# A change to a kernel

A Trainium2 kernel in raw Bass. Each change is traced through the code before it is run; then its result is given, and at the end why.

## The inputs

The reference program's inputs, by name, type and shape:

~~~text
x: float32 [16, 256, 512]
ctx_2048: float32 [16, 256, 512]
L0_attn_Wq: float32 [512, 1024]
L0_attn_Wk: float32 [512, 256]
L0_attn_Wv: float32 [512, 256]
L0_attn_Wo: float32 [1024, 512]
L0_attn_lambda_q1: float32 [32]
L0_attn_lambda_k1: float32 [32]
L0_attn_lambda_q2: float32 [32]
L0_attn_lambda_k2: float32 [32]
L0_attn_gn_w: float32 [1024]
L0_attn_gn_b: float32 [1024]
L0_xattn_QW: float32 [256, 256]
L0_xattn_Qb: float32 [256]
L0_xattn_KW: float32 [256, 256]
L0_xattn_Kb: float32 [256]
L0_xattn_VW: float32 [256, 256]
L0_xattn_Vb: float32 [256]
L0_ffn_router_w: float32 [64, 512]
L0_ffn_w1: float32 [64, 192, 512]
L0_ffn_v1: float32 [64, 192, 512]
L0_ffn_w2: float32 [64, 192, 512]
~~~

## The kernel

This version passes the check below. Parts that the changes do not touch are left out, as marked.

~~~python
import math
from contextlib import ExitStack
import numpy as np
import concourse.bass as bass
from concourse import mybir
FP32 = mybir.dt.float32
BF16 = mybir.dt.bfloat16
I32 = mybir.dt.int32
ALU = mybir.AluOpType
ACT = mybir.ActivationFunctionType
AX = mybir.AxisListType
P = 128
B, T, D = 16, 256, 512
H, KV, DH = 16, 4, 32
TT = T // P
KC = D // P
HD = 2 * DH
# ... lines 18 to 20 left out
ROPE_PARTS = [(0, 512), (512, 512), (1024, 256)]
BANK = 512
EXPERTS, TOPK, FF, CAP = 64, 8, 192, 64
TOKENS = B * T
ROW = D + EXPERTS
PAIRS = EXPERTS // 2
# ... lines 27 to 36 left out
        before = dict(before)
# ... lines 38 to 67 left out
class Round:
# ... lines 69 to 71 left out
        self.before = [dict(u) for u in used[0]]
# ... lines 73 to 85 left out
    def first(self, stage):
# ... lines 87 to 92 left out
def build(nc, x, ctx, wqkv, wo, wx, wr, cols, tabs, w13, w2, out, table):
    with ExitStack() as stack:
        psum = stack.enter_context(nc.psum_tensor("psum", [P, 8, BANK], FP32))
        keys = stack.enter_context(nc.sbuf_tensor("keys", [P, B * P], FP32))
        tab = stack.enter_context(nc.sbuf_tensor("tab", [P, TAB], FP32))
        with ExitStack() as st:
            attention(nc, st, psum, x, ctx, wqkv, wo, wx, wr, cols, tabs, out, table, keys, tab)
        with ExitStack() as st:
            experts(nc, st, psum, w13, w2, out, table, keys, tab)
def alone(eng):
    eng.nop(nofuse=True)
def attention(nc, st, psum, x, ctx, wqkv, wo, wx, wr, cols, tabs, out, table, keys, tab):
    def sb(name, shape, dt=FP32):
        return st.enter_context(nc.sbuf_tensor(name, shape, dt))
    def sem(name):
        return st.enter_context(nc.semaphore(name))
    wqkv_sb = sb("wqkv_sb", [P, KC, NQKV])
    wo_sb = sb("wo_sb", [P, UNITS, D])
    wx_sb = sb("wx_sb", [P, 3, TT, T])
    wr_sb = sb("wr_sb", [P, KC, EXPERTS])
    col = sb("col", [P, COLS])
    ident = tab[:, IDENT:IDENT + P]
# ... lines 115 to 120 left out
    xt, ct, xn, xn2 = (sb(n, [P, TT, D]) for n in ("xt", "ct", "xn", "xn2"))
    xnT = sb("xnT", [P, KC, T])
# ... lines 123 to 132 left out
    x1 = sb("x1", [P, TT, D])
    qx, kx, vx = sb("qx", [P, 2, D]), sb("kx", [P, 2, D]), sb("vx", [P, 4, T])
    pr, prT = sb("pr", [P, 4, D]), sb("prT", [P, 4, D])
    row = sb("row", [P, TT, ROW])
    rT = sb("rT", [P, KC, T])
# ... lines 138 to 144 left out
    prob, rest, chosen, pexp, keyed = (sb(n, [P, TT, EXPERTS]) for n in ("prob", "rest", "chosen", "pexp", "keyed"))
    top = sb("top", [P, TT, TOPK])
    loaded = sem("loaded")
    made = sem("made")
    zeroed = sem("zeroed")
    lam_exp = sem("lam_exp")
    x_in, ctx_in, x1_load = sem("x_in"), sem("ctx_in"), sem("x1_load")
    full = [sem(f"bank{n}_full") for n in range(8)]
    free = [sem(f"bank{n}_free") for n in range(8)]
    stats, ve_in, rooted, normed = ([sem(f"{n}_{m}") for m in ("first", "later")]
                                    for n in ("stats", "ve_in", "rooted", "normed"))
    k_roped, rope_sum = sem("k_roped"), sem("rope_sum")
    v_in = sem("v_in")
    max_in, diff_in = sem("max_in"), sem("diff_in")
    gstat, groot, gdone = sem("gstat"), sem("groot"), sem("gdone")
    xmax, xnorm = sem("xmax"), sem("xnorm")
    row_in, rmax_in = sem("row_in"), sem("rmax_in")
    out_done, row_done = sem("out_done"), sem("row_done")
    step = [None] + [sem(f"step{n}") for n in range(1, 5)]
# ... lines 164 to 174 left out
    def rounds(fori, body):
        for r in range(-1, 2):
            body(r, ROUNDS[r])
        with fori(2, B - 1) as r:
# ... lines 179 to 184 left out
    def _(sp):
        def rows_of(a, i):
            return a[bass.ds(i * T, T), :].rearrange("(t p) d -> p t d", p=P)
        sp.dma_start(tab[:, :], tabs).then_inc(loaded, 16)
        sp.dma_start(xt[:, :, :], rows_of(x, 0)).then_inc(x_in, 16)
        for dst, src in ((col[:, :], cols), (wqkv_sb[:, :, :], wqkv), (wx_sb[:, :, :, :], wx),
                         (wo_sb[:, :, :], wo), (wr_sb[:, :, :], wr)):
            sp.dma_start(dst, src).then_inc(loaded, 16)
        sp.dma_start(ct[:, :, :], rows_of(ctx, 0)).then_inc(ctx_in, 16)
        def body(r, rd, more=True):
            score, turns, sums = rd.at(r)
            if 3 in rd.stages:
                b = r - 1
                if not rd.first(3):
                    sp.wait_ge(out_done, 16 * b)
                    alone(sp)
                    sp.wait_ge(normed[1], 2 * TT * b)
                    alone(sp)
                sp.dma_start(x1[:, :, :], rows_of(x, b)).then_inc(x1_load, 16)
            if 1 in rd.stages and more:
                sp.wait_ge(normed[0], TT * (r + 2))
                alone(sp)
                sp.dma_start(xt[:, :, :], rows_of(x, r + 2)).then_inc(x_in, 16)
            if 3 in rd.stages and 2 in rd.stages:
                bank, turn = sums["vx1"]
                sp.wait_ge(full[bank], turn)
                alone(sp)
                sp.dma_start(ct[:, :, :], rows_of(ctx, r)).then_inc(ctx_in, 16)
            if 4 in rd.stages:
                sp.wait_ge(row_in, r - 1)
                alone(sp)
                sp.dma_start(rows_of(table, r - 2), row[:, :, :]).then_inc(row_done, 16)
            if 3 in rd.stages:
                emptied(sp, sums, "h1")
                alone(sp)
                sp.dma_start(rows_of(out, r - 1), x1[:, :, :]).then_inc(out_done, 16)
        for r in range(-1, 2):
            body(r, ROUNDS[r])
        with nc.sync.Fori(2, B - 2) as r:
            body(r, ROUNDS["loop"])
        body(B - 2, ROUNDS["loop"], more=False)
        for r in range(B - 1, B + 2):
            body(r, ROUNDS[r])
        sp.wait_ge(out_done, 16 * B)
        sp.wait_ge(row_done, 16 * B)
    @block.gpsimd
    def _(pool):
# ... lines 232 to 234 left out
        def body(r, rd):
            score, turns, sums = rd.at(r)
            s1, s2, s3 = (n in rd.stages for n in (1, 2, 3))
            def root(later, b, n):
                k, per = 2 * later + n, (2 * TT if later else TT)
                pool.wait_ge(stats[later], b * per + (n + 1))
                alone(pool)
                nc.gpsimd.tensor_scalar(ve[:, k:k + 1], mv[:, k, 1:2], EPS, None, ALU.add).then_inc(ve_in[later], 1)
                pool.wait_ge(ve_in[later], b * per + (n + 1))
                nc.gpsimd.tensor_tensor(rstd[:, k:k + 1], ve[:, k:k + 1], half[:, 0:1], ALU.pow).then_inc(rooted[later], 1)
            def rope(k):
                lo, n = ROPE_PARTS[k % 3]
# ... lines 247 to 250 left out
                nc.gpsimd.tensor_tensor(qk[:, k // 3, lo:lo + n], rope1[:, k % 2, 0:n], rope2[:, k % 2, 0:n],
                                        ALU.add).then_inc(rope_sum, 1)
# ... lines 253 to 267 left out
            if s1:
# ... lines 269 to 272 left out
                alone(pool)
                nc.gpsimd.tensor_copy(v[:, :, :], v_next[:, :, :]).then_inc(v_in, 1)
        rounds(nc.gpsimd.Fori, body)
    @block.scalar
    def _(act):
        act.wait_ge(zeroed, 2)
        act.wait_ge(made, 3)
        nc.scalar.activation(lam[:, :], dots[:, :], ACT.Exp).then_inc(lam_exp, 1)
        def body(r, rd):
            score, turns, sums = rd.at(r)
            s1, s2, s3, s4 = (n in rd.stages for n in (1, 2, 3, 4))
            def exponentials(j):
                act.wait_ge(max_in, r * UNITS + (j + 1))
                for t in range(TT):
                    for q in range(4):
                        bank, _ = score[f"s{j}" + ("A" if t == 0 else "BC"[q // 2])]
                        lo, n = (q * P, P) if t == 0 else (q % 2 * T, T)
                        k = 4 * t + q
                        ins = nc.scalar.activation(ex[:, j % 2, q, t * P:t * P + n], psum[:, bank, lo:lo + n], ACT.Exp,
                                                   bias=nm[:, j % 2, k:k + 1], scale=SCALE,
                                                   accum_out=den[:, j % 2, k:k + 1])
                        if q == 3 or (t == 1 and q == 1):
                            ins.then_inc(free[bank], 1)
            def turned(j):
                for h in range(2):
                    ps, freed = filled(act, turns, f"dT{j}{h}")
                    nc.scalar.copy(diffT[:, j % 2, h, :], ps[:, 0:3 * P]).then_inc(freed, 1)
# ... lines 300 to 304 left out
            def value(t):
                ps, freed = filled(act, sums, f"kv{t}")
                act.wait_ge(k_roped, (r + 1) * TT + (t + 1))
                nc.scalar.copy(v_next[:, t, :], ps[:, 256:512]).then_inc(freed, 1)
            def halves(ring, name, dst):
                ps, freed = filled(act, ring, name)
                nc.scalar.copy(dst, ps.rearrange("p (a b) -> p a b", a=dst.shape[1])).then_inc(freed, 1)
            def biased(name, n, bias):
                ps, freed = filled(act, sums, name)
                dst = kx if name[0] == "k" else qx
                nc.scalar.activation(dst[:, n, :], ps, ACT.Identity, bias=col[:, bias + n:bias + n + 1]).then_inc(freed, 1)
# ... lines 316 to 328 left out
            if s4:
                for t in range(TT):
                    act.wait_ge(rmax_in, (r - 2) * TT + (t + 1))
                    bank, _ = sums[f"route{t}"]
                    nc.scalar.activation(pexp[:, t, :], psum[:, bank, 0:EXPERTS], ACT.Exp, bias=rnm[:, t:t + 1],
                                         scale=1.0, accum_out=rden1[:, t:t + 1]).then_inc(free[bank], 1)
            unit(5)
            if s3:
                for q in range(4):
                    act.wait_ge(xmax, (r - 1) * 4 + (q + 1))
                    bank, _ = score[f"x{q}"]
                    nc.scalar.activation(pr[:, q, :], psum[:, bank, :], ACT.Exp, bias=nmx[:, q:q + 1], scale=1.0,
# ... lines 341 to 351 left out
            if s1:
                value(1)
                ps, freed = filled(act, turns, "kT")
                for q in range(4):
                    rows = slice(DH * q, DH * q + DH)
                    ins = nc.scalar.copy(kz[rows, :, q, :], ps[rows, :].rearrange("p (a b) -> p a b", a=2))
                ins.then_inc(freed, 1)
                for n in range(4):
                    halves(turns, f"qT{n}", qT[:, 2 * n:2 * n + 2, :])
        rounds(nc.scalar.Fori, body)
    @block.vector
    def _(dve):
        vec = nc.vector
        dve.wait_ge(loaded, 16 * 6)
        vec.tensor_tensor(prod[:, 0, :], col[:, LAM:LAM + DH], col[:, LAM + DH:LAM + 2 * DH], ALU.mult)
        vec.tensor_tensor(prod[:, 1, :], col[:, LAM + 2 * DH:LAM + 3 * DH], col[:, LAM + 3 * DH:LAM + 4 * DH],
                          ALU.mult).then_inc(made, 1)
        vec.tensor_scalar(gnw[:, :], col[:, GW:GW + UNITS], 1.0 - LAMBDA_INIT, None, ALU.mult)
        vec.tensor_scalar(gnb[:, :], col[:, GB:GB + UNITS], 1.0 - LAMBDA_INIT, None, ALU.mult)
        vec.tensor_copy(ident_b[:, :], ident)
        vec.tensor_copy(tri_b[:, :, :], tab[:, TRI:TRI + 4 * P].rearrange("p (a b) -> p a b", a=4)).then_inc(made, 1)
        dve.wait_ge(made, 2)
        vec.tensor_reduce(dots[:, :], prod[:, :, :], AX.X, ALU.add).then_inc(made, 1)
        vec.tensor_copy(keycol[:, :], tab[:, KEY0:KEY0 + TT]).then_inc(made, 1)
        dve.wait_ge(lam_exp, 1)
        vec.scalar_tensor_tensor(out=neglam[:, :], in0=lam[:, 1:2], scalar=LAMBDA_INIT, in1=lam[:, 0:1],
                                 op0=ALU.subtract, op1=ALU.subtract).then_inc(made, 1)
        dve.wait_ge(made, 5)
        dve.wait_ge(zeroed, 2)
        def body(r, rd):
# ... lines 382 to 385 left out
            def after(stage, ins):
                steps[stage] += 1
                ins.then_inc(step[stage], 1)
                dve.wait_ge(step[stage], batch[stage] * STEPS[stage] + steps[stage])
            def measure(later, n, src):
                k = 2 * later + n
                after(3 if later else 1, vec.bn_stats(st6[:, k, :], src))
                alone(dve)
                vec.bn_aggr(mv[:, k, :], st6[:, k, :]).then_inc(stats[later], 1)
            def normalise(later, n, src, dst):
                k, per = 2 * later + n, (2 * TT if later else TT)
                dve.wait_ge(rooted[later], batch[3 if later else 1] * per + (n + 1))
                vec.tensor_scalar(dst, src, mv[:, k, 0:1], rstd[:, k:k + 1], ALU.subtract, ALU.mult).then_inc(normed[later], 1)
            def halves(ring, name, dst):
                ps, freed = filled(dve, ring, name)
                vec.tensor_copy(dst, ps.rearrange("p (a b) -> p a b", a=dst.shape[1])).then_inc(freed, 1)
            def rope(k):
# ... lines 403 to 408 left out
                src = ps[:, 0:n].rearrange("p (g d) -> p g d", d=DH)
# ... lines 410 to 413 left out
                vec.tensor_tensor(b[:, :, 0:h], src[:, :, h:DH], sin[:, 0:h].unsqueeze(1).broadcast_to([P, g, h]), ALU.mult)
                vec.tensor_tensor(b[:, :, h:DH], src[:, :, 0:h], sin[:, h:DH].unsqueeze(1).broadcast_to([P, g, h]), ALU.mult)
                ins = vec.tensor_tensor(a, src, cos.unsqueeze(1).broadcast_to([P, g, DH]), ALU.mult)
                ins.then_inc(freed if part < 2 else k_roped, 1)
            def maxima(j):
                for part, at in zip("ABC", (0, 4, 6)):
                    ps, _ = filled(dve, score, f"s{j}{part}")
                    n = 4 if part == "A" else 2
                    ins = vec.tensor_reduce(mx[:, j % 2, at:at + n], ps.rearrange("p (a b) -> p a b", a=n), AX.X, ALU.max)
                after(2, ins)
                vec.tensor_scalar(nm[:, j % 2, :], mx[:, j % 2, :], -SCALE, None, ALU.mult).then_inc(max_in, 1)
            def difference(j):
# ... lines 426 to 428 left out
                after(2, vec.reciprocal(rden[:, j % 2, :], den[:, j % 2, :]))
                d = den[:, j % 2, :].rearrange("p (a i) -> p a i", i=2)
                rd_ = rden[:, j % 2, :].rearrange("p (a i) -> p a i", i=2)
                after(2, vec.scalar_tensor_tensor(out=cmul[:, j % 2, :], in0=rd_[:, :, 1], scalar=neglam[:, 0:1],
                                                  in1=d[:, :, 0], op0=ALU.mult, op1=ALU.mult))
                for t in range(TT):
                    for h in range(2):
                        s = slice(t * P, P + 2 * t * P)
                        ins = vec.scalar_tensor_tensor(out=diff[:, j % 2, h, s], in0=ex[:, j % 2, 2 * h + 1, s],
                                                       scalar=cmul[:, j % 2, 2 * t + h:2 * t + h + 1],
                                                       in1=ex[:, j % 2, 2 * h, s], op0=ALU.mult, op1=ALU.add)
                ins.then_inc(diff_in, 1)
            def scaled(j):
                ps, freed = filled(dve, sums, f"pv{j}")
                r1 = rden[:, j % 2, :].rearrange("p (a i) -> p a i", i=2)[:, :, 0:1].broadcast_to([P, 4, HD])
                vec.tensor_tensor(osc[:, j % 2, :, :].rearrange("p t (h d) -> p (t h) d", h=2),
                                  ps[:, 0:T].rearrange("p (a d) -> p a d", d=HD), r1, ALU.mult).then_inc(freed, 1)
# ... lines 446 to 462 left out
            def residual(t):
# ... lines 464 to 466 left out
                vec.tensor_tensor(x1[:, t, :], x1[:, t, :], ps, ALU.add).then_inc(freed, 1)
                emptied(dve, sums, f"wo{t}")
                measure(1, t, x1[:, t, :])
            def choose():
                emptied(dve, sums, "route0")
                emptied(dve, sums, "route1")
                after(4, vec.reciprocal(rr[:, :], rden1[:, :]))
                vec.tensor_scalar(prob[:, 0, :], pexp[:, 0, :], rr[:, 0:1], None, ALU.mult)
                after(4, vec.tensor_scalar(prob[:, 1, :], pexp[:, 1, :], rr[:, 1:2], None, ALU.mult))
                alone(dve)
                vec.max(top[:, 0, :], prob[:, 0, :])
                after(4, vec.max(top[:, 1, :], prob[:, 1, :]))
                after(4, vec.tensor_reduce(s8[:, :], top[:, :, :], AX.X, ALU.add))
                vec.reciprocal(r8[:, :], s8[:, :])
# ... lines 481 to 483 left out
                for t in range(TT):
                    vec.tensor_scalar(keyed[:, t, :], chosen[:, t, :], keycol[:, t:t + 1], None, ALU.mult)
                    ins = vec.scalar_tensor_tensor(out=row[:, t, D:ROW], in0=prob[:, t, :], scalar=r8[:, t:t + 1],
                                                   in1=chosen[:, t, :], op0=ALU.mult, op1=ALU.mult)
                ins.then_inc(row_in, 1)
# ... lines 489 to 517 left out
            def gap4():
                if s4:
                    for t in range(TT):
                        ps, _ = filled(dve, sums, f"route{t}")
                        after(4, vec.tensor_reduce(rmx[:, t:t + 1], ps[:, 0:EXPERTS], AX.X, ALU.max))
                        vec.tensor_scalar(rnm[:, t:t + 1], rmx[:, t:t + 1], -1.0, None, ALU.mult).then_inc(rmax_in, 1)
            def gap5():
                if s3:
                    for q in range(4):
                        ps, _ = filled(dve, score, f"x{q}")
                        after(3, vec.tensor_reduce(mxx[:, q:q + 1], ps, AX.X, ALU.max))
                        vec.tensor_scalar(nmx[:, q:q + 1], mxx[:, q:q + 1], -1.0, None, ALU.mult).then_inc(xmax, 1)
# ... lines 530 to 532 left out
            def gap6():
                if s3:
                    for q in range(4):
                        emptied(dve, score, f"x{q}")
                    after(3, vec.reciprocal(rdenx[:, :], denx[:, :]))
                    for q in range(4):
                        vec.tensor_scalar(pr[:, q, :], pr[:, q, :], rdenx[:, q:q + 1], None, ALU.mult).then_inc(xnorm, 1)
# ... lines 540 to 546 left out
            def gap8():
                if s1:
                    rope(5)
                if s4:
                    ps, freed = filled(dve, turns, "keyT")
                    after(4, vec.tensor_scalar(keycol[:, :], keycol[:, :], -1.0, None, ALU.add))
                    alone(dve)
                    vec.tensor_copy(keys[:, bass.ds((r - 2) * P, P)], ps[:, 0:P]).then_inc(freed, 1)
                if s3:
                    for t in range(TT):
                        ps, freed = filled(dve, sums, f"h{t}")
                        vec.scalar_tensor_tensor(out=x1[:, t, :], in0=ps, scalar=col[:, VB + t:VB + t + 1],
                                                 in1=x1[:, t, :], op0=ALU.add, op1=ALU.add).then_inc(freed, 1)
                        emptied(dve, sums, f"h{t}")
                        measure(1, TT + t, x1[:, t, :])
            def gap9():
                if s3:
                    if not rd.first(3):
                        dve.wait_ge(row_done, (r - 1) * 16)
                    for t in range(TT):
                        normalise(1, TT + t, x1[:, t, :], row[:, t, 0:D])
# ... lines 568 to 571 left out
            if s2:
                emptied(dve, sums, f"oT{UNITS - 1}")
                alone(dve)
                for j in range(UNITS):
                    ins = vec.bn_aggr(gmv[:, j, :], go6[:, j, :])
                ins.then_inc(gstat, 1)
# ... lines 578 to 580 left out
                after(2, vec.tensor_tensor(gsq[:, :], gdev[:, :], gdev[:, :], ALU.mult))
                vec.tensor_tensor(gdev[:, :], gsq[:, :], gmv[:, :, 1], ALU.add).then_inc(freed, 1)
                ps, freed = filled(dve, sums, "gvar")
                vec.tensor_scalar(gve[:, :], ps[:, 0:UNITS], EPS, None, ALU.add).then_inc(freed, 1)
                dve.wait_ge(groot, r + 1)
                after(2, vec.tensor_tensor(ga[:, :], grs[:, :], gnw[:, :], ALU.mult))
                after(2, vec.tensor_tensor(gsq[:, :], gm[:, :], ga[:, :], ALU.mult))
                after(2, vec.tensor_tensor(gb[:, :], gnb[:, :], gsq[:, :], ALU.subtract))
                for j in range(UNITS):
                    ins = vec.tensor_scalar(oT[:, j, :], oT[:, j, :], ga[:, j:j + 1], gb[:, j:j + 1], ALU.mult, ALU.add)
                ins.then_inc(gdone, 1)
            for n in rd.stages:
                assert steps[n] == STEPS[n], (n, steps)
        rounds(nc.vector.Fori, body)
    @block.tensor
    def _(pe):
        for n in range(8):
            pe.sem_inc(free[n], 1)
        pe.wait_ge(loaded, 16 * 6)
        pe.wait_ge(made, 2)
        def mm(out_, lhsT, rhs, start, stop):
            return nc.tensor.matmul(out_, lhsT, rhs, start=start, stop=stop)
        def body(r, rd):
            score, turns, sums = rd.at(r)
            s1, s2, s3, s4 = (n in rd.stages for n in (1, 2, 3, 4))
            def turn(name, pieces):
                ps, done = begin(pe, turns, name)
                for n, piece in enumerate(pieces):
                    ins = nc.tensor.transpose(ps[:, n * P:(n + 1) * P], piece, ident)
                ins.then_inc(done, 1)
            def product(name, groups, n=BANK):
                ps, done = begin(pe, sums, name)
                for g, pairs in enumerate(groups):
                    for k, (lhsT, rhs) in enumerate(pairs):
                        ins = mm(ps[:, g * n:(g + 1) * n], lhsT, rhs, k == 0, k == len(pairs) - 1)
                ins.then_inc(done, 1)
            def scores(j):
                g = j // 4
                ps, done = begin(pe, score, f"s{j}A")
                mm(ps, qT[:, j, 0:P], kz[:, g, :, 0:P], True, False)
                mm(ps, ident_b[:, :], tri_b[:, :, :], False, True).then_inc(done, 1)
                for k, part in enumerate("BC"):
                    ps, done = begin(pe, score, f"s{j}{part}")
                    mm(ps, qT[:, j, P:2 * P], kz[:, g, 2 * k:2 * k + 2, :], True, False)
                    mm(ps.rearrange("p (a b) -> p a b", a=2)[:, :, P:2 * P], ident_b[:, :], tri_b[:, 0:2, :],
# ... lines 626 to 630 left out
            def weigh(j):
# ... lines 632 to 636 left out
                for h in range(2):
                    vh = v[:, :, (2 * (j // 4) + h) * HD:(2 * (j // 4) + h + 1) * HD]
                    dT = diffT[:, j % 2, h, :]
                    mm(ps[:, h * HD:(h + 1) * HD], dT[:, 0:P], vh[:, 0, :], True, True)
                    mm(ps[:, P + h * HD:P + (h + 1) * HD], dT[:, P:2 * P], vh[:, 0, :], True, False)
                    ins = mm(ps[:, P + h * HD:P + (h + 1) * HD], dT[:, 2 * P:3 * P], vh[:, 1, :], False, True)
                ins.then_inc(done, 1)
            def turn_output(j):
                emptied(pe, sums, f"pv{j}")
                ps, done = begin(pe, sums, f"oT{j}")
                for t in range(TT):
                    ins = nc.tensor.transpose(ps[:, t * P:(t + 1) * P], osc[:, j % 2, t, :], ident)
                ins.then_inc(done, 1)
# ... lines 650 to 662 left out
            def qkv(t, part):
                product(("qa", "qb", "kv")[part] + str(t),
                        [[(xnT[:, c, t * P:(t + 1) * P], wqkv_sb[:, c, part * BANK:(part + 1) * BANK]) for c in range(KC)]])
# ... lines 666 to 693 left out
                emptied(pe, turns, "xnT0")
                emptied(pe, turns, "xnT1")
                qkv(0, 0)
            if s4:
                pe.wait_ge(normed[1], (r - 1) * (2 * TT))
                for n in range(2):
                    turn(f"rT{n}", [row[:, t, c * P:(c + 1) * P] for c in (2 * n, 2 * n + 1) for t in range(TT)])
            if s1:
                qkv(0, 1)
            unit(4)
            if s3:
                pe.wait_ge(normed[1], (r - 1) * (2 * TT) + TT)
                for n in range(2):
                    product(f"qx{n}", [[(wx_sb[:, 0, t, n * P:(n + 1) * P], xn2[:, t, :]) for t in range(TT)]])
                context_v(0)
            if s4:
                emptied(pe, turns, "rT0")
                emptied(pe, turns, "rT1")
                for t in range(TT):
                    product(f"route{t}", [[(rT[:, c, t * P:(t + 1) * P], wr_sb[:, c, :]) for c in range(KC)]], EXPERTS)
            unit(5)
            if s3:
                for name in ("kx0", "kx1", "qx0", "qx1"):
                    emptied(pe, sums, name)
                for q in range(4):
                    ps, done = begin(pe, score, f"x{q}")
                    mm(ps, qx[:, 0, q * P:(q + 1) * P], kx[:, 0, :], True, False)
                    mm(ps, qx[:, 1, q * P:(q + 1) * P], kx[:, 1, :], False, True).then_inc(done, 1)
            if s1:
                qkv(0, 2)
                qkv(1, 0)
            unit(6)
            if s3:
                context_v(1)
            unit(7)
            if s3:
                turn_weights(0)
                turn_weights(1)
            if s1:
                qkv(1, 1)
            if s3:
                turn_weights(2)
                turn_weights(3)
            unit(8)
            if s1:
                qkv(1, 2)
            if s4:
                pe.wait_ge(row_in, r - 1)
                turn("keyT", [keyed[:, :, :].rearrange("p a b -> p (a b)")])
            if s3:
                emptied(pe, turns, "pT2")
                emptied(pe, turns, "pT3")
                emptied(pe, sums, "vx0")
                emptied(pe, sums, "vx1")
                for n in range(2):
                    product(f"h{n}", [[(vx[:, k, n * P:(n + 1) * P], prT[:, k, :]) for k in range(4)]])
            unit(9)
            if s1:
                pe.wait_ge(rope_sum, (r + 2) * (3 * TT))
                turn("kT", [qk[:, t, (UNITS + g) * P:(UNITS + g + 1) * P] for g in range(2) for t in range(TT)])
                turn_queries(0)
            unit(10)
            if s1:
                for n in range(1, 4):
                    turn_queries(n)
            if s2:
                heads = tab[:, HEADS:HEADS + P]
                pe.wait_ge(gstat, r + 1)
                product("gmean", [[(heads, gmv[:, :, 0])]], UNITS)
                emptied(pe, sums, "gmean")
                product("gvar", [[(heads, gdev[:, :])]], UNITS)
            if s1:
                emptied(pe, turns, "qT2")
                emptied(pe, turns, "qT3")
            for ring in (score, turns, sums):
                ring.ended()
        rounds(nc.tensor.Fori, body)
    block_context.__exit__(None, None, None)
def experts(nc, st, psum, w13, w2, out, table, keys, tab):
    def sb(name, shape, dt=FP32):
# ... lines 774 to 783 stand in the diff
    slot = sb("slot", [EXPERTS, CAP])
    sloti, low, high = (sb(n, [EXPERTS, CAP], I32) for n in ("sloti", "low", "high"))
    held = sb("held", [EXPERTS, CAP])
    rowf = sb("rowf", [EXPERTS, 2, CAP])
# ... lines 788 to 809 stand in the diff
    moe_step = sem("moe_step")
    turn_ps = [psum[:, n, :] for n in range(2)]
    hidden_ps = [psum[:, 2 + n, 0:2 * FF] for n in range(2)]
    gate_ps = [psum[:, 4 + n, 0:2 * P] for n in range(2)]
    y_ps = [psum[:, 6 + n, :] for n in range(2)]
# ... lines 815 to 824 stand in the diff
            sp.dma_start(out[TOKENS:TOKENS + CAP, :], zeros[:, :]).then_inc(zero_out, 16)
# ... lines 826 to 838 stand in the diff
                nc.gpsimd.tensor_copy(gidx[n][:, :], from_idx[:, bass.ds(k, 1)]).then_inc(idx_in, 1)
                pool.wait_ge(idx_in, k + 1)
                alone(pool)
# ... lines 842 to 883 stand in the diff
            rounds = CAP // 8
            def earliest(src, dst, call):
                for r in range(rounds):
                    vec.max(dst[:, 8 * r:8 * r + 8], src).then_inc(pick, 1)
                    dve.wait_ge(pick, call * rounds + r + 1)
                    if r < rounds - 1:
                        vec.match_replace(src, dst[:, 8 * r:8 * r + 8], src, 0.0).then_inc(picked_out, 1)
                        dve.wait_ge(picked_out, call * (rounds - 1) + r + 1)
            earliest(keys[:, :], firsts[:, :], 0)
            dve.wait_ge(joined, 32)
            earliest(both[:, :], slot[:, :], 1)
            done = [0]
            def then(ins):
                done[0] += 1
                ins.then_inc(rows_in, 1)
                dve.wait_ge(rows_in, done[0])
            then(vec.tensor_scalar(sloti[:, :], slot[:, :], -1.0, float(TOKENS), ALU.mult, ALU.add))
            then(vec.tensor_scalar(low[:, :], sloti[:, :], B - 1, 8, ALU.bitwise_and, ALU.logical_shift_left))
            then(vec.tensor_scalar(high[:, :], sloti[:, :], 4, T - 1, ALU.logical_shift_right, ALU.bitwise_and))
            then(vec.tensor_tensor(tmp[:, :], low[:, :], high[:, :], ALU.add))
            then(vec.tensor_scalar(held[:, :], slot[:, :], 0.5, None, ALU.is_gt))
            then(vec.tensor_tensor(rowf[:, 0, :], tmp[:, :], held[:, :], ALU.mult))
            then(vec.tensor_copy(rowf[:, 1, :], rowf[:, 0, :]))
            then(vec.tensor_tensor(tmp[:, :], tab[0:EXPERTS, SPARE:SPARE + CAP], held[:, :], ALU.mult))
            then(vec.tensor_tensor(tmp[:, :], tab[0:EXPERTS, SPARE:SPARE + CAP], tmp[:, :], ALU.subtract))
            then(vec.tensor_tensor(rows_to[:, :], tmp[:, :], rowf[:, 0, :], ALU.add))
            dve.wait_ge(index_in, 1)
            dup = turn_ps[0][:, 0:EXPERTS].rearrange("p (k e) -> p k e", e=2)
# ... lines 912 to 936 stand in the diff
            pe.wait_ge(rows_in, 10)
# ... lines 938 to 972 stand in the diff
    tri = np.where(np.arange(P)[None, :] > np.arange(P)[:, None], MASKED, 0.0)
    tabs[:, TRI:TRI + 4 * P] = np.tile(tri, (1, 4))
    tabs[:, HEADS:HEADS + P] = np.kron(np.eye(P // HD), np.full((HD, HD), 1.0 / HD))
    inv = (1.0 / np.float32(10000.0) ** (np.arange(0, DH, 2, dtype=np.float32) / np.float32(DH))).astype(np.float32)
    angle = (np.arange(T, dtype=np.float32)[:, None] * inv[None, :]).astype(np.float32).astype(np.float64)
    for t in range(TT):
        a = angle[t * P:(t + 1) * P]
        tabs[:, COS + t * DH:COS + (t + 1) * DH] = np.concatenate([np.cos(a), np.cos(a)], 1)
        tabs[:, SIN + t * DH:SIN + (t + 1) * DH] = np.concatenate([-np.sin(a), np.sin(a)], 1)
        tabs[:, KEY0 + t] = TOKENS - B * (t * P + np.arange(P))
    tabs[:, SPARE:SPARE + CAP] = TOKENS + np.arange(CAP)
    return tabs
def chunks(w):
    return np.ascontiguousarray(w.reshape(-1, P, w.shape[-1]).transpose(1, 0, 2))
def kernel(x, ctx_2048, L0_attn_Wq, L0_attn_Wk, L0_attn_Wv, L0_attn_Wo, L0_attn_lambda_q1, L0_attn_lambda_k1,
           L0_attn_lambda_q2, L0_attn_lambda_k2, L0_attn_gn_w, L0_attn_gn_b, L0_xattn_QW, L0_xattn_Qb, L0_xattn_KW,
           L0_xattn_Kb, L0_xattn_VW, L0_xattn_Vb, L0_ffn_router_w, L0_ffn_w1, L0_ffn_v1, L0_ffn_w2):
    import concourse.bacc as bacc
    from concourse.bass_utils import run_bass_kernel_spmd
    heads = np.array([[4 * (2 * (j // 4) + h) + j % 4 for h in range(2)] for j in range(UNITS)]).reshape(-1)
    pairs = np.concatenate([np.arange(0, DH, 2), np.arange(1, DH, 2)])
    inner = np.concatenate([i * DH + pairs for i in range(2)])
    q_cols = (heads[:, None] * HD + inner[None, :]).reshape(-1)
    k_cols = (np.arange(KV)[:, None] * HD + inner[None, :]).reshape(-1)
    o_rows = (heads[:, None] * HD + np.arange(HD)[None, :]).reshape(-1)
    a = {k: np.asarray(w) for k, w in locals().items() if k.startswith("L0_")}
    def columns(v):
        return v.reshape(-1, P).T
    lams = np.concatenate([a[f"L0_attn_lambda_{n}"] for n in ("q1", "k1", "q2", "k2")])
    cols = np.concatenate([columns(a["L0_attn_gn_w"][o_rows]), columns(a["L0_attn_gn_b"][o_rows]),
                           columns(a["L0_xattn_Qb"]), columns(a["L0_xattn_Kb"]), columns(a["L0_xattn_Vb"]),
                           np.broadcast_to(lams, (P, 4 * DH))], axis=1)
    w13 = np.concatenate([a["L0_ffn_w1"], a["L0_ffn_v1"]], axis=1)
    w13 = w13.transpose(0, 2, 1).reshape(EXPERTS, KC, P, 2 * FF).transpose(0, 2, 1, 3)
    arrays = {
        "x": np.asarray(x).reshape(TOKENS, D),
        "ctx": np.asarray(ctx_2048).reshape(TOKENS, D),
        "wqkv": chunks(np.concatenate([a["L0_attn_Wq"][:, q_cols], a["L0_attn_Wk"][:, k_cols], a["L0_attn_Wv"]], 1)),
        "wo": chunks(a["L0_attn_Wo"][o_rows]),
        "wx": np.stack([chunks(a[f"L0_xattn_{n}W"].T) for n in "QKV"], 1),
# ... lines 1013 to 1020 stand in the diff
    args = [nc.dram_tensor(k, v.shape, FP32, kind="ExternalInput").ap() for k, v in arrays.items()]
    out = nc.dram_tensor("out", (TOKENS + CAP, D), FP32, kind="ExternalOutput").ap()
    table = nc.dram_tensor("table", (TOKENS, ROW), FP32, kind="Internal").ap()
    build(nc, *args, out, table)
    r = run_bass_kernel_spmd(nc, [arrays], core_ids=[0])
    return r.results[0]["out"][:TOKENS].reshape(B, T, D)
~~~

## The check

Each version is built for the chip and then run in the instruction-level simulator with its race detector on. The run must end, and the outputs must be finite and agree with the reference within bounds. A version can fail by a data race, a semaphore race, a deadlock, NaN or inf, wrong values, a read of memory that it has not written, or a refusal by the build. The simulator fills memory that was never written with NaN and refuses most reads of bytes that still belong to an earlier tile.

## Change 1, to the kernel above

~~~diff
--- before.py
+++ after.py
@@ -774,10 +774,16 @@
         return st.enter_context(nc.sbuf_tensor(name, shape, dt))
     def sem(name):
         return st.enter_context(nc.semaphore(name))
+    def pairs(fori, pair):
+        with fori(0, PAIRS // SLOTS - 1) as i:
+            for n in range(SLOTS):
+                pair(i * SLOTS + n, i, n)
+        for n in range(SLOTS):
+            pair(PAIRS - SLOTS + n, PAIRS // SLOTS - 1, n, SLOTS - n)
     SLOTS = 4
-    w13_sb = [sb(f"w13_sb{n}", [P, KC, 2 * FF]) for n in range(SLOTS)]
-    w2a_sb = [sb(f"w2a_sb{n}", [P, D]) for n in range(SLOTS)]
-    w2b_sb = [sb(f"w2b_sb{n}", [FF - P, D]) for n in range(SLOTS)]
+    w13_sb = [sb(f"w13_sb{n}", [P, 2, KC * 2 * FF]) for n in range(SLOTS)]
+    w2a_sb = [sb(f"w2a_sb{n}", [P, 2, D]) for n in range(SLOTS)]
+    w2b_sb = [sb(f"w2b_sb{n}", [FF - P, 2, D]) for n in range(SLOTS)]
     ident = tab[:, IDENT:IDENT + P]
     firsts = sb("firsts", [P, CAP])
     both = sb("both", [EXPERTS, 2 * CAP])
@@ -788,22 +794,23 @@
     tmp, rows_to = sb("tmp", [EXPERTS, CAP]), sb("rows_to", [EXPERTS, CAP])
     from_idx = sb("from_idx", [P, PAIRS], I32)
     to_idx = sb("to_idx", [CAP, EXPERTS], I32)
-    gidx = [sb(f"gidx{n}", [P, 1], I32) for n in range(2)]
+    gidx = [sb(f"gidx{n}", [P, 1], I32) for n in range(SLOTS)]
     sidx = [sb(f"sidx{n}", [CAP, 1], I32) for n in range(2)]
-    gx = [sb(f"gx{n}", [P, ROW]) for n in range(2)]
+    gx = [sb(f"gx{n}", [P, ROW]) for n in range(SLOTS)]
     wcol = [sb(f"wcol{n}", [P, 1]) for n in range(2)]
     gxT = [sb(f"gxT{n}", [P, KC, P]) for n in range(2)]
-    eh, sig, gate = sb("eh", [P, FF]), sb("sig", [P, FF]), sb("gate", [P, FF])
+    eh = [sb(f"eh{n}", [P, FF]) for n in range(2)]
+    sig, gate = ([sb(f"{name}{n}", [P, FF]) for n in range(2)] for name in ("sig", "gate"))
     g = [sb(f"g{n}", [P, FF]) for n in range(2)]
     gT = [sb(f"gT{n}", [P, 2, P]) for n in range(2)]
-    y = [sb(f"y{n}", [P, D]) for n in range(2)]
+    y = [sb(f"y{n}", [P, D]) for n in range(SLOTS)]
     zeros = sb("zeros", [CAP, D])
     pick, joined = sem("pick"), sem("joined")
     picked_out, rows_in, index_in = sem("picked_out"), sem("rows_in"), sem("index_in")
     zero_in, zero_out = sem("zero_in"), sem("zero_out")
     w_in = [sem(f"w_in{n}") for n in range(SLOTS)]
     idx_in, sidx_in, added = sem("idx_in"), sem("sidx_in"), sem("added")
-    gx_in = [sem(f"gx_in{n}") for n in range(2)]
+    gx_in = [sem(f"gx_in{n}") for n in range(SLOTS)]
     gx_turned, gxT_in, wcol_in = sem("gx_turned"), sem("gxT_in"), sem("wcol_in")
     hidden, eh_in, g_in, g_turned, gT_in, y_full, y_in = (
         sem(n) for n in ("hidden", "eh_in", "g_in", "g_turned", "gT_in", "y_full", "y_in"))
@@ -815,10 +822,11 @@
     with nc.Block() as block:
         @block.sync
         def _(sp):
-            def weights(e, n):
-                sp.dma_start(w13_sb[n][:, :, :], w13[bass.ds(e * P, P), :].rearrange("p (c f) -> p c f", c=KC)).then_inc(w_in[n], 16)
-                sp.dma_start(w2a_sb[n][:, :], w2[bass.ds(e * FF, P), :]).then_inc(w_in[n], 16)
-                sp.dma_start(w2b_sb[n][:, :], w2[bass.ds(e * FF + P, FF - P), :]).then_inc(w_in[n], 16)
+            def weights(k, n):
+                e = bass.ds(2 * k, 2)
+                for dst, src in ((w13_sb[n][:, :, :], w13[e]), (w2a_sb[n][:, :, :], w2[e, 0:P, :]),
+                                 (w2b_sb[n][:, :, :], w2[e, P:FF, :])):
+                    sp.dma_start(dst, src.rearrange("h p f -> p h f")).then_inc(w_in[n], 16)
             for n in range(SLOTS):
                 weights(n, n)
             sp.wait_ge(zero_in, 1)
@@ -826,13 +834,15 @@
             sp.wait_ge(pick, 8)
             sp.dma_start(both[:, 0:CAP], firsts[0:EXPERTS, :]).then_inc(joined, 16)
             sp.dma_start(both[:, CAP:2 * CAP], firsts[EXPERTS:P, :]).then_inc(joined, 16)
-            with nc.sync.Fori(0, EXPERTS // SLOTS - 1) as i:
+            with nc.sync.Fori(0, PAIRS // SLOTS - 1) as i:
                 for n in range(SLOTS):
-                    sp.wait_ge(y_full, i * 2 + (n // 2 + 1))
+                    sp.wait_ge(y_full, i * SLOTS + (n + 1))
+                    alone(sp)
                     weights(i * SLOTS + (SLOTS + n), n)
         @block.gpsimd
         def _(pool):
             nc.gpsimd.memset(zeros[:, :], 0.0).then_inc(zero_in, 1)
+            pool.sem_inc(added, 128)
             pool.wait_ge(zero_out, 16)
             pool.wait_ge(index_in, 2)
             def fetch(k, n):
@@ -842,42 +852,52 @@
                 nc.gpsimd.indirect_dma_start(
                     out=gx[n][:, :], out_offset=None, in_=table,
                     in_offset=bass.IndirectOffsetOnAxis(ap=gidx[n][:, 0:1], axis=0)).then_inc(gx_in[n], 16)
-            def add(i, n):
-                k = 2 * i + n
+            def add(k, n, h):
+                pool.wait_ge(added, k * 32 + (128 + 16 * h))
+                alone(pool)
+                nc.gpsimd.tensor_copy(sidx[h][:, :], to_idx[:, bass.ds(2 * k + h, 1)]).then_inc(sidx_in, 1)
+                pool.wait_ge(sidx_in, 2 * k + (h + 1))
+                alone(pool)
+                nc.gpsimd.indirect_dma_start(
+                    out=out, out_offset=bass.IndirectOffsetOnAxis(ap=sidx[h][:, 0:1], axis=0),
+                    in_=y[n][h * CAP:(h + 1) * CAP, :], in_offset=None, compute_op=ALU.add).then_inc(added, 16)
+            def pair(k, n, more=True):
                 pool.wait_ge(y_in, k + 1)
                 alone(pool)
-                for h in range(2):
-                    nc.gpsimd.tensor_copy(sidx[h][:, :], to_idx[:, bass.ds(2 * k + h, 1)]).then_inc(sidx_in, 1)
-                for h in range(2):
-                    pool.wait_ge(sidx_in, 2 * k + 2)
-                    if h:
-                        pool.wait_ge(added, 32 * k + 16)
-                    alone(pool)
-                    nc.gpsimd.indirect_dma_start(
-                        out=out, out_offset=bass.IndirectOffsetOnAxis(ap=sidx[h][:, 0:1], axis=0),
-                        in_=y[n][h * CAP:(h + 1) * CAP, :], in_offset=None, compute_op=ALU.add).then_inc(added, 16)
-                pool.wait_ge(added, 32 * k + 32)
-                alone(pool)
-            fetch(0, 0)
-            fetch(1, 1)
-            with nc.gpsimd.Fori(0, PAIRS // 2 - 1) as i:
-                for n in range(2):
-                    add(i, n)
-                    fetch(2 * i + n + 2, n)
-            for n in range(2):
-                add(PAIRS // 2 - 1, n)
+                add(k, n, 0)
+                if more:
+                    fetch(k + 3, (n + 3) % SLOTS)
+                add(k, n, 1)
+            for n in range(3):
+                fetch(n, n)
+            with nc.gpsimd.Fori(0, PAIRS // SLOTS - 1) as i:
+                for n in range(SLOTS):
+                    pair(i * SLOTS + n, n)
+            for n in range(SLOTS):
+                pair(PAIRS - SLOTS + n, n, n == 0)
+            pool.wait_ge(added, PAIRS * 32 + 128)
         @block.scalar
         def _(act):
-            with nc.scalar.Fori(0, PAIRS // 2) as i:
-                for n in range(2):
-                    k = 2 * i + n
-                    act.wait_ge(gx_turned, k + 1)
-                    nc.scalar.copy(gxT[n][:, :, :], turn_ps[n].rearrange("p (c s) -> p c s", c=KC)).then_inc(gxT_in, 1)
-                    act.wait_ge(hidden, k + 1)
-                    nc.scalar.activation(eh[:, :], hidden_ps[n][:, 0:FF], ACT.Exp, scale=-1.0).then_inc(eh_in, 1)
-                    act.wait_ge(g_turned, k + 1)
-                    nc.scalar.copy(gT[n][:, 0, :], gate_ps[n][:, 0:P])
-                    nc.scalar.copy(gT[n][0:FF - P, 1, :], gate_ps[n][0:FF - P, P:2 * P]).then_inc(gT_in, 1)
+            def tokens(k, n):
+                act.wait_ge(gx_turned, k + 1)
+                nc.scalar.copy(gxT[n % 2][:, :, :], turn_ps[n % 2].rearrange("p (c s) -> p c s", c=KC)).then_inc(gxT_in, 1)
+            def exponential(k, n):
+                act.wait_ge(hidden, k + 1)
+                nc.scalar.activation(eh[n % 2][:, :], hidden_ps[n % 2][:, 0:FF], ACT.Exp, scale=-1.0).then_inc(eh_in, 1)
+            def gated(k, n):
+                act.wait_ge(g_turned, k + 1)
+                nc.scalar.copy(gT[n % 2][:, 0, :], gate_ps[n % 2][:, 0:P])
+                nc.scalar.copy(gT[n % 2][0:FF - P, 1, :], gate_ps[n % 2][0:FF - P, P:2 * P]).then_inc(gT_in, 1)
+            tokens(0, 0)
+            exponential(0, 0)
+            tokens(1, 1)
+            def pair(k, i, n, left=SLOTS):
+                if left > 1:
+                    exponential(k + 1, n + 1)
+                gated(k, n)
+                if left > 2:
+                    tokens(k + 2, n + 2)
+            pairs(nc.scalar.Fori, pair)
         @block.vector
         def _(dve):
             vec = nc.vector
@@ -912,25 +932,30 @@
             vec.tensor_copy(from_idx[0:CAP, :], dup[0:CAP, :, 0])
             vec.tensor_copy(from_idx[CAP:P, :], dup[CAP:P, :, 1])
             vec.tensor_copy(to_idx[:, :], turn_ps[1][0:CAP, 0:EXPERTS]).then_inc(index_in, 1)
-            with nc.vector.Fori(0, PAIRS // 2) as i:
-                for m in range(2):
-                    k = 2 * i + m
-                    dve.wait_ge(gx_in[m], i * 16 + 16)
-                    alone(dve)
-                    vec.tensor_copy(wcol[m][0:CAP, :], gx[m][0:CAP, bass.ds(D + 2 * k, 1)])
-                    vec.tensor_copy(wcol[m][CAP:P, :], gx[m][CAP:P, bass.ds(D + 1 + 2 * k, 1)]).then_inc(wcol_in, 1)
-                    dve.wait_ge(eh_in, k + 1)
-                    alone(dve)
-                    vec.tensor_scalar(sig[:, :], eh[:, :], 1.0, None, ALU.add).then_inc(moe_step, 1)
-                    dve.wait_ge(moe_step, 3 * k + 1)
-                    vec.reciprocal(gate[:, :], sig[:, :]).then_inc(moe_step, 1)
-                    dve.wait_ge(moe_step, 3 * k + 2)
-                    vec.tensor_tensor(sig[:, :], hidden_ps[m][:, 0:FF], gate[:, :], ALU.mult).then_inc(moe_step, 1)
-                    dve.wait_ge(moe_step, 3 * k + 3)
-                    vec.tensor_tensor(g[m][:, :], hidden_ps[m][:, FF:2 * FF], sig[:, :], ALU.mult).then_inc(g_in, 1)
-                    dve.wait_ge(wcol_in, k + 1)
-                    dve.wait_ge(y_full, k + 1)
-                    vec.tensor_scalar(y[m][:, :], y_ps[m], wcol[m][:, 0:1], None, ALU.mult).then_inc(y_in, 1)
+            def silu(k, i, n):
+                m = n % SLOTS
+                dve.wait_ge(gx_in[m], i * 16 + (n // SLOTS * 16 + 16))
+                alone(dve)
+                vec.tensor_copy(wcol[n % 2][0:CAP, :], gx[m][0:CAP, bass.ds(D + 2 * k, 1)])
+                vec.tensor_copy(wcol[n % 2][CAP:P, :], gx[m][CAP:P, bass.ds(D + 1 + 2 * k, 1)]).then_inc(wcol_in, 1)
+                dve.wait_ge(eh_in, k + 1)
+                alone(dve)
+                vec.tensor_scalar(sig[n % 2][:, :], eh[n % 2][:, :], 1.0, None, ALU.add).then_inc(moe_step, 1)
+                dve.wait_ge(moe_step, 3 * k + 1)
+                vec.reciprocal(gate[n % 2][:, :], sig[n % 2][:, :]).then_inc(moe_step, 1)
+                dve.wait_ge(moe_step, 3 * k + 2)
+                vec.tensor_tensor(sig[n % 2][:, :], hidden_ps[n % 2][:, 0:FF], gate[n % 2][:, :], ALU.mult).then_inc(moe_step, 1)
+                dve.wait_ge(moe_step, 3 * k + 3)
+                vec.tensor_tensor(g[n % 2][:, :], hidden_ps[n % 2][:, FF:2 * FF], sig[n % 2][:, :], ALU.mult).then_inc(g_in, 1)
+            silu(0, 0, 0)
+            def pair(k, i, n, left=SLOTS):
+                if left > 1:
+                    silu(k + 1, i, n + 1)
+                dve.wait_ge(wcol_in, k + 1)
+                dve.wait_ge(added, k * 32 + 32)
+                dve.wait_ge(y_full, k + 1)
+                vec.tensor_scalar(y[n][:, :], y_ps[n % 2], wcol[n % 2][:, 0:1], None, ALU.mult).then_inc(y_in, 1)
+            pairs(nc.vector.Fori, pair)
         @block.tensor
         def _(pe):
             mm = nc.tensor.matmul
@@ -938,35 +963,48 @@
             nc.tensor.transpose(turn_ps[0][:, 0:EXPERTS], rowf[:, :, :].rearrange("e a s -> e (a s)"), ident[0:EXPERTS, 0:EXPERTS])
             nc.tensor.transpose(turn_ps[1][0:CAP, 0:EXPERTS], rows_to[:, :], ident[0:EXPERTS, 0:EXPERTS]).then_inc(index_in, 1)
             pe.wait_ge(index_in, 2)
-            with nc.tensor.Fori(0, PAIRS // 2) as i:
-                for n in range(2):
-                    k = 2 * i + n
-                    pe.wait_ge(gx_in[n], i * 16 + 16)
-                    for c in range(KC):
-                        ins = nc.tensor.transpose(turn_ps[n][:, c * P:(c + 1) * P], gx[n][:, c * P:(c + 1) * P], ident)
-                    ins.then_inc(gx_turned, 1)
-                    pe.wait_ge(gxT_in, k + 1)
-                    for h in range(2):
-                        pe.wait_ge(w_in[2 * n + h], i * 48 + 48)
-                    alone(pe)
-                    for c in range(KC):
-                        for h in range(2):
-                            ins = mm(hidden_ps[n][h * CAP:(h + 1) * CAP, :], gxT[n][:, c, h * CAP:(h + 1) * CAP],
-                                     w13_sb[2 * n + h][:, c, :], start=(c == 0), stop=(c == KC - 1), skip_group_check=True)
-                    ins.then_inc(hidden, 1)
-                    pe.wait_ge(g_in, k + 1)
-                    nc.tensor.transpose(gate_ps[n][:, 0:P], g[n][:, 0:P], ident)
-                    nc.tensor.transpose(gate_ps[n][0:FF - P, P:2 * P], g[n][:, P:FF], ident).then_inc(g_turned, 1)
-                    pe.wait_ge(gT_in, k + 1)
-                    alone(pe)
+            def turn_tokens(k, i, n):
+                m = n % SLOTS
+                pe.wait_ge(gx_in[m], i * 16 + (n // SLOTS * 16 + 16))
+                for c in range(KC):
+                    ins = nc.tensor.transpose(turn_ps[n % 2][:, c * P:(c + 1) * P], gx[m][:, c * P:(c + 1) * P], ident)
+                ins.then_inc(gx_turned, 1)
+            def hidden_layer(k, i, n):
+                m = n % SLOTS
+                pe.wait_ge(gxT_in, k + 1)
+                pe.wait_ge(w_in[m], i * 48 + (n // SLOTS * 48 + 48))
+                alone(pe)
+                for c in range(KC):
                     for h in range(2):
                         s = slice(h * CAP, (h + 1) * CAP)
-                        mm(y_ps[n][s, :], gT[n][:, 0, s], w2a_sb[2 * n + h][:, :], start=True, stop=False, skip_group_check=True)
+                        ins = mm(hidden_ps[n % 2][s, :], gxT[n % 2][:, c, s], w13_sb[m][:, h, c * 2 * FF:(c + 1) * 2 * FF],
+                                 start=(c == 0), stop=(c == KC - 1), skip_group_check=True)
+                ins.then_inc(hidden, 1)
+            def turn_gated(k, n):
+                pe.wait_ge(g_in, k + 1)
+                nc.tensor.transpose(gate_ps[n % 2][:, 0:P], g[n % 2][:, 0:P], ident)
+                nc.tensor.transpose(gate_ps[n % 2][0:FF - P, P:2 * P], g[n % 2][:, P:FF], ident).then_inc(g_turned, 1)
+            def output_layer(k, n):
+                pe.wait_ge(gT_in, k + 1)
+                alone(pe)
+                for lo, w in ((0, w2a_sb), (P, w2b_sb)):
+                    rows = P if lo == 0 else FF - P
                     for h in range(2):
                         s = slice(h * CAP, (h + 1) * CAP)
-                        ins = mm(y_ps[n][s, :], gT[n][0:FF - P, 1, s], w2b_sb[2 * n + h][:, :], start=False, stop=True,
-                                 skip_group_check=True)
-                    ins.then_inc(y_full, 1)
+                        ins = mm(y_ps[n % 2][s, :], gT[n % 2][0:rows, lo // P, s], w[n][:, h, :],
+                                 start=(lo == 0), stop=(lo > 0), skip_group_check=True)
+                ins.then_inc(y_full, 1)
+            turn_tokens(0, 0, 0)
+            hidden_layer(0, 0, 0)
+            turn_tokens(1, 0, 1)
+            def pair(k, i, n, left=SLOTS):
+                if left > 1:
+                    hidden_layer(k + 1, i, n + 1)
+                turn_gated(k, n)
+                if left > 2:
+                    turn_tokens(k + 2, i, n + 2)
+                output_layer(k, n)
+            pairs(nc.tensor.Fori, pair)
 def constants():
     tabs = np.zeros((P, TAB), np.float32)
     tabs[:, IDENT:IDENT + P] = np.eye(P)
@@ -1013,8 +1051,8 @@
         "wr": chunks(a["L0_ffn_router_w"].T),
         "cols": cols,
         "tabs": constants(),
-        "w13": w13.reshape(EXPERTS * P, KC * 2 * FF),
-        "w2": a["L0_ffn_w2"].reshape(EXPERTS * FF, D),
+        "w13": w13.reshape(EXPERTS, P, KC * 2 * FF),
+        "w2": a["L0_ffn_w2"].reshape(EXPERTS, FF, D),
     }
     arrays = {k: np.ascontiguousarray(v) for k, v in arrays.items()}
     nc = bacc.Bacc("TRN2", target_bir_lowering=False, num_devices=1)
~~~

### Trace

1. The diff, hunk by hunk.
   - Helper `pairs`: loop of 7 trips of 4, then a tail of 4.
   - `w13_sb`, `w2a_sb`, `w2b_sb` hold two experts per slot, 4 slots.
   - `gidx`, `gx`, `y`, `gx_in` go from 2 to 4. `eh`, `sig`, `gate` become pairs.
   - SP: `weights(k, n)` loads a pair with three DMAs and waits on `y_full`.
   - Pool: `added` starts with `sem_inc(added, 128)`; `add` and `fetch` are rearranged.
   - ACT, DVE and PE are pipelined one or two pairs ahead on banks of parity `n % 2`.
   - Host: `w13` and `w2` become three-dimensional.

2. Space. Weights take 4*(12288 + 4096 + 4096) = 81920 B, the same as 4 slots holding two experts instead of one: growth 40960 B. `gx` grows by 4608, `y` by 4096, the three gate buffers by 2304 B. The printed large buffers come to about 130 KiB, against about 208 KiB usable. The exact `TAB` is left out, but the margin is wide. No space fault is visible.

3. Weights. `w13[e]` with `e = bass.ds(2 * k, 2)` is [2, 128, 1536]; rearranged it is [128, 2, 1536], matching the destination. `w2[e, P:FF, :]` becomes [64, 2, 512], also matching. Partitions stay in dim 0 on the SBUF side. The host order (expert, P, c, f) agrees with `w13_sb[m][:, h, c * 2 * FF:(c + 1) * 2 * FF]`. One slot load adds 48. PE waits `i * 48 + (n // SLOTS * 48 + 48)`: pair 0 gives 48; pair 4, called from i=0 with n=4, gives 96; pair 31 from the tail, i=7, n=3, gives 384 = 8*48. SP reloads slot n after `y_full >= 4i+n+1`, hence after the last matmul of pair 4i+n. Trips 0..6 load pairs 4..31. This closes.

4. Are fetches in time, and is their slot free? Prologue: 0, 1, 2. Pair k fetches k+3 into (k+3)%4; loop k=0..27 gives 3..30, and the tail with `n == 0` gives 31. Counts for `gx_in[m]`: pair 5 from i=0, n=5 waits 32, its second fetch. Slot (k+3)%4 last held pair k-1. Pool has seen `y_in >= k+1`, and DVE produced that after its `wcol` copies of k-1 and after `y_full >= k+1`, which lies behind PE's transposes of k-1. The old gather has also finished reading `gidx`, since DVE waited its `gx_in`. Closed by `pool.wait_ge(y_in, k + 1)`.

5. Can `added` be met wrongly? `add(k, n, h)` waits 32k + 128 + 16h, exactly 128 plus all earlier adds. Thus (0,0) waits 128, (0,1) waits 144, (31,1) waits 1136, and the end waits 1152. One scatter is in flight at a time, so no partial count of a later DMA can fill in. `sidx[h]` is rewritten only after its old reader landed, and two accumulates never overlap in `out`. DVE waits 32k+32 before writing `y[n]`: for k=0..3 the values 32..128 are met by the initial 128; for k=4 the value 160 means both adds of pair 0 landed.

6. Is the mixed use of `added` legal? The Trainium skill's DMA rules say a DMA semaphore must be 0 at its first DMA use. Here it is 128. All waits are computed with that offset, and the first scatter is issued after `pool.wait_ge(added, 128)`, so the arithmetic and order hold. Whether the builder objects cannot be read from the code; it remains a risk rather than a shown fault.

7. PSUM on PE, pair k. Order: hidden(k+1), turn_gated(k), turn_tokens(k+2), output(k).
   - `hidden_ps[(k+1)%2]`: the readers of k-1 ended before `g_in >= k`, waited by `turn_gated(k-1)`; the ACT read precedes via `eh_in`.
   - `turn_ps[k%2]` for k+2: ACT's read of k ended at `gxT_in >= k+1`, waited in `hidden_layer(k)`. The index reads of banks 0 and 1 end before `index_in` 2.
   - `gate_ps[k%2]`: `gT_in >= k-1` was waited in output(k-2).
   - `y_ps[k%2]`: DVE's read for k-2 precedes silu(k) in its strict FIFO; silu(k) leads to `g_in`, `g_turned`, `gT_in >= k+1`. Closed.
   - The start flags clear per bank and quadrant; halves h use partitions 0-63 and 64-127, so neither clears the other.

8. SBUF buffers. `gxT[k%2]` rewritten by tokens(k+2): ACT already waited `hidden >= k+1`. `eh[(k+1)%2]`: gated(k-1) waited `g_turned >= k`, behind DVE's use. `gT[k%2]`: `g_turned >= k+1` follows output(k-2), and matmuls complete in order. `g[(k+1)%2]`: DVE waited `y_full >= k`, after the transpose of k-1. `sig` and `gate` alternate, with `moe_step` waits 3k+1..3k+3 between uses.

9. `wcol`: DVE y(k-1) reads `wcol[(k-1)%2]`, then silu(k+1) writes the same buffer after only the `gx_in` wait and a nop. Does anything order this write after read? No semaphore is needed from elsewhere: the skill makes VectorE strict FIFO, and the next operation starts after the pipe empties; its stale-data warning concerns read after write, and the neighbouring read of `wcol` for k is guarded by `wcol_in`. An earlier reader finishes reading before a later writer writes. It is the closest same-engine pair in the change.

10. Cycle test. Start: PE turns 0, does hidden 0, turns 1; ACT does tokens 0, exponential 0, tokens 1; DVE does silu 0. Pair 0: PE hidden 1 has its tokens; ACT exponential 1 follows; turn_gated 0 has `g_in` 1; ACT gated 0; PE turns 2, fetched in the prologue; output 0. DVE silu 1 then y 0 meets `y_full` 1; Pool adds, fetches 3. Middle k=10: turn_tokens(12) needs the fetch in Pool pair 9, after y(9), which needs only output(9) and adds of pair 5. Last: k=29 turns 31, fetched in pair 28; k=30 does hidden 31; k=31 only turn_gated and output. `left` is 4,3,2,1 in the tail on all three engines, so counts end at 32.

11. Weighing. No wrong count, stale buffer or cycle was found. The riskiest new access is DVE's write of `y[n]` against the scatter reading it, closed by `dve.wait_ge(added, k * 32 + 32)` with the offset 128. What remains is the nonzero start of a DMA semaphore and the unsignalled `wcol` reuse. The forecast is a pass.

Verdict before the run: it passes the check (chance of passing: 82 in 100).

### Result

The version failed with a data race.

~~~text
RaceCondition: Single-core race (core 0)
WRITE(wcol0) without proper synchronization with prior op READ(wcol0) which is DVE instruction #3377, but this WRITE is only synchronized with DVE instructions through #3375.
Prior Instruction I-5483 : DVE TensorScalarPtr wait:S[y_full]>=R[DVE_tmp_5440] out=[dt.float32@y0_set:[[512, 128], [1, 512]]] in=[dt.float32@psum_set+3072:[[4096, 128], [1, 512]], dt.float32@wcol0_set:[[1, 128], [1, 1]]] op0=AluOpType.mult reverse0=False op1=AluOpType.bypass reverse1=False apply_transpose=False is_tensor_scalar_addr=False is_scalar_tensor_tensor=False is_tensor_tensor_scan=False negate_second_output=False  update:S[y_in]++1
Current Instruction I-5486 : DVE TensorCopy out=[dt.float32@wcol0_set:[[1, 64], [1, 1]]] in=[dt.float32@gx2_set:R[DVE_tmp_5493][[576, 64], [1, 1]]] 
~~~

## Trying a fix

The WRITE is the `tensor_copy` into `wcol[n % 2][0:CAP, :]` from `gx2`, so `silu(2)`. The READ, DVE instruction #3377, is the `tensor_scalar` of pair 0 into `y0` with scalar `wcol0`. The writer is synchronized only through #3375. Step 9 names this pair, but takes queue order for enough. The new `pair` issues `silu(k + 1, i, n + 1)` straight after y(k-1), which reads the same parity. The waits on `gx_in`, `wcol_in`, `moe_step` and `y_full` all count work before that read. The old body held a whole further pair between them. The call `silu(k + 1, i, n + 1)` set it off. With both `wcol` buffers kept, the repair must show DVE the completion of y(k-1). Its `y_in` increment is number k, so `y_in >= k` before the call does this and keeps the pipelining and both buffers. `sig`, `gate`, `eh` and `g` are already covered by `moe_step` or `y_full`.

~~~diff
--- before.py
+++ after.py
@@ -951,4 +951,5 @@
             def pair(k, i, n, left=SLOTS):
                 if left > 1:
+                    dve.wait_ge(y_in, k)
                     silu(k + 1, i, n + 1)
                 dve.wait_ge(wcol_in, k + 1)
~~~

Before silu(2) DVE now waits for `y_in` 1, which the read of `wcol0` posts; in the tail the waits are 28, 29 and 30. For k=0 the wait is for 0 and is met at once. Each counted increment belongs to an earlier DVE instruction, so no cycle arises, and no space is added. It also orders the `y_ps` read before later gate work. A second hidden race elsewhere in the pipelining, or the nonzero start of `added`, remains the risk. Chance of passing: 86 in 100.

The patched version stopped with an error in the simulator.

~~~text
RuntimeError: Attempt to update semaphore #162 added in software dma but it must start at 0 and instead its value is 128
~~~

### A second try, on top of the first

The race on `wcol0` no longer shows. What stops the run now is a second fault that it hid: the first scatter of `add` is a software DMA that updates `added`, which holds 128 from `pool.sem_inc(added, 128)`. The simulator demands 0 there. Step 6 saw this only as a risk. The 128 existed so that `dve.wait_ge(added, k * 32 + 32)` is met for k=0..3 without a negative count. A repair must start `added` at 0 and still hold y(k) until both adds of pair k-4 landed. The copy for add(k-3, 0) posts increment 2(k-3)+1 of `sidx_in`, after Pool waited for all adds through pair k-4. With `sidx_in`, a compute semaphore, started at 6, DVE waits for 2k+1, which is never negative; Pool's own waits on it grow by 6, and the 128 leaves its waits on `added`.

~~~diff
--- before.py
+++ after.py
@@ -843,5 +843,5 @@
         def _(pool):
             nc.gpsimd.memset(zeros[:, :], 0.0).then_inc(zero_in, 1)
-            pool.sem_inc(added, 128)
+            pool.sem_inc(sidx_in, 6)
             pool.wait_ge(zero_out, 16)
             pool.wait_ge(index_in, 2)
@@ -854,8 +854,8 @@
                     in_offset=bass.IndirectOffsetOnAxis(ap=gidx[n][:, 0:1], axis=0)).then_inc(gx_in[n], 16)
             def add(k, n, h):
-                pool.wait_ge(added, k * 32 + (128 + 16 * h))
+                pool.wait_ge(added, k * 32 + 16 * h)
                 alone(pool)
                 nc.gpsimd.tensor_copy(sidx[h][:, :], to_idx[:, bass.ds(2 * k + h, 1)]).then_inc(sidx_in, 1)
-                pool.wait_ge(sidx_in, 2 * k + (h + 1))
+                pool.wait_ge(sidx_in, 2 * k + (h + 7))
                 alone(pool)
                 nc.gpsimd.indirect_dma_start(
@@ -876,5 +876,5 @@
             for n in range(SLOTS):
                 pair(PAIRS - SLOTS + n, n, n == 0)
-            pool.wait_ge(added, PAIRS * 32 + 128)
+            pool.wait_ge(added, PAIRS * 32)
         @block.scalar
         def _(act):
@@ -954,5 +954,5 @@
                     silu(k + 1, i, n + 1)
                 dve.wait_ge(wcol_in, k + 1)
-                dve.wait_ge(added, k * 32 + 32)
+                dve.wait_ge(sidx_in, 2 * k + 1)
                 dve.wait_ge(y_full, k + 1)
                 vec.tensor_scalar(y[n][:, :], y_ps[n % 2], wcol[n % 2][:, 0:1], None, ALU.mult).then_inc(y_in, 1)
~~~

`added` now starts at 0 and ends at 1024. DVE waits 1, 3, 5 for k=0..2, met by the 6; k=3 waits 7, the copy for add(0, 0); k=4 waits 9, posted after pair 0 landed. Pool reaches the copy for add(k-3, 0) with `y_in >= k-2` only, so no cycle arises. Its waits run 7 to 70. The guard of `y[n]` now passes through Pool. An unseen race in the rest of the loop remains the risk. Chance of passing: 84 in 100.

The patched version passed the check.

The run confirms that both faults are gone: `y_in >= k` orders the rewrite of `wcol`, and `added` starts at 0. It does not test every interleaving, and the patched version was not run on a chip. The second forecast's "`y_in >= k-2` only" is false: that copy also waits for `added` at 32(k-3). The first forecast's cover for `eh` is misnamed: ACT rewrites `eh`, and it waits on neither `moe_step` nor `y_full`; its wait for `g_turned >= k` in `gated` of k-1 is what covers DVE's read. Both patches add some order: `silu(k + 1)` cannot overlap `y` of k-1, and y(k) waits for Pool's copy in add(k-3, 0).

## Why change 1 failed

The race detector does not take DVE program order as covering a write after a read; a wait or an explicit drain has to cover the reader's completion. Before the change one did: `fetch(2 * i + n + 2, n)` came after `add`, hence after `y_in` of the reader of the same `wcol`, and the copies waited for that gather. In the changed loop the gather for pair k+2 follows only `y_in >= k`, which covers `y` of k-1 but not of k. `alone(dve)` counts nothing.

The second fault has its own rule. The Trainium skill's DMA rules ask that a DMA's semaphore be 0 at its first DMA use, and the simulator refuses a software DMA whose semaphore starts elsewhere. The old `added` received no increment before its first scatter. Arithmetic that allows for the offset does not lift the rule.

Harm on a chip from the write after read is unclear: the skill says that an instruction that is not held may start before the pipe empties, and its measured stale data concern reads after writes.

The trace in hindsight. Step 9 found the exact pair and closed it wrongly: "the next operation starts after the pipe empties". The skill's section on the DRAIN adds that a next operation that is not held starts earlier, and its held model gives no hold for the first copy: the SBUF start quadrants match, and `y`'s tensor input is in PSUM. The sentence that an earlier reader finishes first had no source. Step 4 already held the missing fact, that pair k fetches k+3 after `y_in >= k+1`; shifted by one, it falls one short of the reader of `wcol[k % 2]`. Step 10's "needs only output(9) and adds of pair 5" leaves out silu(10), which stands before y(9) in DVE's queue; no cycle comes of it, since PE does hidden 10 before output 9.

Step 6 quoted the rule that `added` broke, then set the arithmetic of the waits against it. The run after the first patch shows that the nonzero start is a fault by itself. Step 5's waits with the offset 128 were counted rightly, but rested on a start that the simulator refuses. A stated rule that the code breaks should have weighed far more in the forecast of 82.

To carry over. When prefetch distance grows or a stage moves ahead of its consumer, recompute for each buffer which semaphore wait now covers its last reader before the next write, same-engine pairs on VectorE included. Check buffers left at the old depth first. Start every semaphore that a software DMA updates at 0; a head start can go on a compute semaphore that no DMA updates.
